# A change to a kernel

A Trainium2 kernel in raw Bass. Each change is traced through the code before it is run; then its result is given, and at the end why.

## The inputs

The reference program's inputs, by name, type and shape:

~~~text
x: float32 [2, 512, 128]
ctx_768: float32 [2, 154, 96]
mask_1x1xSxS2_bk0: bool [1, 1, 512, 154]
L0_xattn_ln_gamma: float32 [128]
L0_xattn_ln_beta: float32 [128]
L0_xattn_Wq: float32 [128, 1024]
L0_xattn_Wkv: float32 [96, 2048]
L0_xattn_Wo: float32 [1024, 128]
L0_xattn_bo: float32 [128]
L0_ffn_gate_w: float32 [8, 128]
L0_ffn_up_w: float32 [8, 128, 128]
L0_ffn_up_b: float32 [8, 128]
L0_ffn_down_w: float32 [8, 128, 128]
L0_ffn_down_b: float32 [8, 128]
L0_ffn_sh_up_w: float32 [128, 128]
L0_ffn_sh_up_b: float32 [128]
L0_ffn_sh_down_w: float32 [128, 128]
L0_ffn_sh_down_b: float32 [128]
L1_xattn_Wq: float32 [128, 512]
L1_xattn_Wk: float32 [96, 512]
L1_xattn_Wv: float32 [96, 512]
L1_xattn_Wo: float32 [512, 128]
L1_xattn_bo: float32 [128]
L1_ffn_Wq: float32 [128, 128]
L1_ffn_Wk: float32 [128, 128]
L1_ffn_Wv: float32 [128, 128]
L1_ffn_Wo: float32 [128, 128]
L1_ffn_g1: float32 [128]
L1_ffn_b1: float32 [128]
L1_ffn_g2: float32 [128]
L1_ffn_b2: float32 [128]
L1_ffn_Wg: float32 [128, 8]
L1_ffn_W1: float32 [8, 128, 64]
L1_ffn_W2: float32 [8, 64, 128]
~~~

## The kernel

This version passes the check below. Parts that the changes do not touch are left out, as marked.

~~~python
import struct
from contextlib import ExitStack
import concourse.bass as bass
from concourse import mybir
F32 = mybir.dt.float32
BF16 = mybir.dt.bfloat16
U32 = mybir.dt.uint32
ALU = mybir.AluOpType
ACT = mybir.ActivationFunctionType
AX = mybir.AxisListType
P = 128
EPS = 1e-5
MINUS_ONES = struct.unpack("<f", bytes([0x80, 0xBF] * 2))[0]
BLOCKED = -float(2.0 ** 100)
def build(nc, t, out):
    B, S, D = t["x"].shape
    _, T, C = t["ctx_768"].shape
    QT = S // P
    R = T - P
    STRIP = 32
    G4 = 4
    DH = 64
    H0 = t["L0_xattn_Wq"].shape[1] // DH
    H1 = t["L1_xattn_Wq"].shape[1] // DH
    E = t["L0_ffn_up_w"].shape[0]
    HS, DS = 16, 8
    XSCALE = float(DH) ** -0.5
    SSCALE = float(DS) ** -0.5
    EH = t["L1_ffn_W1"].shape[2]
    CHUNKS = [(c, min(P, G4 * T - c), list(range(c // T, (min(c + P, G4 * T) - 1) // T + 1)))
              for c in range(0, G4 * T, P)]
    BLOCKS = [(k, h) for k, (_, _, hs) in enumerate(CHUNKS) for h in hs]
    FIRST = [BLOCKS.index((k, hs[0])) for k, (_, _, hs) in enumerate(CHUNKS)]
    assert (B, S, D, DH, QT) == (2, 512, 128, 64, 4) and R <= STRIP and HS * DS == D and 2 * EH == P
    ctx = ExitStack()
    with ctx:
        def sb(name, shape, dt=F32):
            return ctx.enter_context(nc.sbuf_tensor(name, shape, dt))
        def sem(name):
            return ctx.enter_context(nc.semaphore(name))
        class Room:
            def __init__(self, tensor):
                self.tensor, self.used = tensor, 0
            def take(self, n, dt=F32):
                v = self.tensor[:, self.used:self.used + n]
                self.used += n
                return v if dt is F32 else v.bitcast(dt)
        NPT = 16
        PT = sb("PT", [P, NPT, S])
        m = Room(PT[:, 10:NPT, :].rearrange("p c s -> p (c s)"))
        x = sb("x", [P, B, QT, D])
        OT_ = sb("OT", [P, (H0 // 2 + 1) * S])
        xh = sb("xh", [P, B, QT, D])
        xT = sb("xT", [P, B, S])
        ident = sb("ident", [P, P])
        identb = sb("identb", [P, P], BF16)
        rows = sb("rows", [16, P])
        cols = sb("cols", [P, 16])
        bo = sb("bo", [P, 3, D])
        mhalf = sb("mhalf", [P, 16])
        stats = sb("stats", [P, B, QT, 6])
        mv = sb("mv", [P, B, QT, 2])
        ve = sb("ve", [P, B, QT])
        rstd = sb("rstd", [P, B, QT])
        v2 = sb("v2", [P, B, QT])
        r2 = sb("r2", [P, B, QT])
        ctxm = m.take(B * C).rearrange("p (b c) -> p b c", b=B)
        ctxr = m.take(B * C).rearrange("p (b c) -> p b c", b=B)[0:STRIP]
        ctxT = m.take(B * G4 * T).rearrange("p (b r k) -> p b r k", b=B, r=G4)
        masku = m.take(QT * T // 4, mybir.dt.uint8).rearrange("p (q k) -> p q k", q=QT)
        maskb = m.take(QT * T // 2, BF16).rearrange("p (q k) -> p q k", q=QT)
        Wqk = m.take(2 * D).rearrange("p (i d) -> p i d", i=2)
        maskf = OT_[:, 0:QT * T].rearrange("p (q k) -> p q k", q=QT)
        allow = sb("allow", [P, QT, 4])
        own = sb("own", [P, len(BLOCKS)])
        class Layer:
            pass
        xa = []
        for n, H in enumerate((H0, H1)):
            a = Layer()
            a.n, a.H, a.G = n, H, H // G4
            words = H * DH + H // 2 * D + H // 2 * B * T + 2 * 2 * S
            words += B * H // G4 * len(BLOCKS) * DH
            if n == 0:
                self_words = (B + 3 + 2 + B * HS // 4 + B * HS // 4) * S
                words = max(words + 2 * (E + 1) * P, self_words) + B * QT * HS * STRIP
            a.words = words
            a.space = sb(f"space{n}", [P, words])
            m = Room(a.space)
            a.Wk = sb(f"Wk{n}", [P, H * DH])
            a.Wv = sb(f"Wv{n}", [P, H * DH])
            a.Wq = m.take(H * DH)
            a.Wo = m.take(H // 2 * D).rearrange("p (c d) -> p c d", d=D)
            a.KT = m.take(H // 2 * B * T).rearrange("p (c b k) -> p c b k", c=H // 2, b=B)
            a.QT = m.take(2 * 2 * S).rearrange("p (u c s) -> p u c s", u=2, c=2)
            a.VB = m.take(B * a.G * len(BLOCKS) * DH).rearrange("p (b g k d) -> p b g k d", b=B, g=a.G, d=DH)
            if n == 0:
                upw = m.take((E + 1) * P).rearrange("p (e h) -> p e h", h=P)
                dnw = m.take((E + 1) * D).rearrange("p (e d) -> p e d", d=D)
            xa.append(a)
        OT = OT_[:, :].rearrange("p (c s) -> p c s", s=S)
        spare = sb("spare", [P, 2 * QT * G4 * DH])
        PQ_SLOTS = 6
        first_slots = PT[:, 5:10, :].rearrange("p c s -> p (c s)")
        def pq(n, u, q):
            i = (QT * u + q) % PQ_SLOTS
            w = G4 * T
            return first_slots[:, i * w:(i + 1) * w] if i < 4 else spare[:, (i - 4) * w:(i - 3) * w]
        def hidden(n, b):
            if n == b:
                return PT[:, 0:E + 1, :]
            return OT if n == 0 else OT[:, B:, :]
# ... lines 113 to 132 left out
        iota = sb("iota", [P, E])
        iotai = sb("iotai", [P, E], mybir.dt.int32)
        oh = sb("oh", [P, B, QT, 2, E])
        comb = sb("comb", [P, B, QT, E])
# ... lines 137 to 141 left out
        m = Room(xa[0].space)
        y = m.take(B * QT * D).rearrange("p (b q d) -> p b q d", b=B, q=QT)
        qk = [[m.take(S // 2, BF16) for _ in range(3)] for _ in range(2)]
        qkr = m.take(2 * S).rearrange("p (i s) -> p i s", i=2)
        stackq = [m.take(HS // 2 * S // 2, BF16).rearrange("p (c s) -> p c s", s=S) for _ in range(B)]
        stackk = [m.take(HS // 2 * S // 2, BF16).rearrange("p (c s) -> p c s", s=S) for _ in range(B)]
        TERMS = 6 * DS
        wide_v = QT * HS * STRIP
        m.used = xa[0].words - B * wide_v
        VS = [m.take(wide_v) for _ in range(B)]
        VS = [v.rearrange("p (q h d) -> p q h d", q=QT, h=HS) for v in VS]
        m = Room(spare)
        OS = m.take(2 * S).rearrange("p (i s) -> p i s", i=2)
        On = m.take(QT * HS * DS).rearrange("p (q h d) -> p q h d", q=QT, h=HS)
        zs = sb("zs", [P, 2, QT, G4])
        scratch = nc.dram_tensor("parts_scratch", [B, 2, 6, P, S], BF16).ap()
        pS = [ctx.enter_context(nc.psum_tensor(f"pS{i}", [P, 1024], F32)) for i in range(2)]
        pT = [ctx.enter_context(nc.psum_tensor(f"pT{i}", [P, 512], F32)) for i in range(2)]
        pC = [ctx.enter_context(nc.psum_tensor(f"pC{i}", [P, 512], F32)) for i in range(2)]
        BANK = {f"{r}{i}": b[i] for r, b in (("S", pS), ("T", pT), ("C", pC)) for i in range(2)}
        FULL = {n: sem(f"{n}_full") for n in BANK}
        FREE = {n: sem(f"{n}_free") for n in BANK}
        RING = {"S": ("S0", "S1"), "T": ("T0", "T1"), "C": ("C0", "C1"), "W": ("T0", "T1", "C1"), "A": ("C0",)}
        uses = {r: 0 for r in RING}
        turns = {n: 0 for n in BANK}
        at = {}
        W = {k: sem(f"ld_{k}") for k in ("x0", "x1", "ctx", "rows", "mask", "Wq0", "Wk0", "Wv0", "Wo0", "bo", "gate",
                                         "upw", "dnw", "Wq1", "Wk1", "Wv1", "Wo1", "Wg", "Ws", "W1", "W2")}
        ident_ready = sem("ident_ready")
        consts = sem("consts")
        ctx_ready = sem("ctx_ready")
        ctx_pads = sem("ctx_pads")
        wv_pads = sem("wv_pads")
        p_ready = sem("p_ready")
        nm_ready = sem("nm_ready")
        stats_ready = sem("stats_ready")
        rstd_ready = sem("rstd_ready")
        xh_ready = sem("xh_ready")
        xb_ready = sem("xb_ready")
        mask_ready = sem("mask_ready")
        allow_ready = sem("allow_ready")
        mp_ready = sem("mp_ready")
        lg_ready = sem("lg_ready")
        ex_ready = sem("ex_ready")
        rounded = [sem("q_rounded"), sem("k_rounded")]
        thirds = [sem("q_thirds"), sem("k_thirds")]
        cparts_ready = sem("cparts_ready")
        kpads_ready = sem("kpads_ready")
# ... lines 190 to 195 left out
        stored = sem("stored")
        chain = {e: sem(f"{e}_chain") for e in ("dve", "act", "pool")}
        links = dict.fromkeys(chain, 0)
        block = ctx.enter_context(nc.Block())
        units = [[(b, g) for b in range(B) for g in range(H // G4)] for H in (H0, H1, HS)]
        AHEAD = units[1].index((1, H1 // G4 - 1))
        PARKS = (3, 4)
        STACK_LOADS = 4
        def filled(eng, key):
            bank, turn = at[key]
            eng.wait_ge(FULL[bank], turn + 1)
            return BANK[bank]
        def freed(key):
            return FREE[at[key][0]]
        def taken(eng, key):
            eng.wait_ge(freed(key), at[key][1] + 1)
        def link(eng, name, ins):
            links[name] += 1
            ins.then_inc(chain[name], 1)
            eng.wait_ge(chain[name], links[name])
        @block.tensor
        def _(pe):
            mm = nc.tensor.matmul
            tr = nc.tensor.transpose
            def claim(ring, key):
                bank = RING[ring][uses[ring] % len(RING[ring])]
                assert key not in at, key
                at[key] = (bank, turns[bank])
                if turns[bank]:
                    pe.wait_ge(FREE[bank], turns[bank])
                uses[ring] += 1
                turns[bank] += 1
                return BANK[bank]
            def warm(ring, count):
                bank = RING[ring][uses[ring] % len(RING[ring])]
                if turns[bank]:
                    pe.wait_ge(FREE[bank], turns[bank])
                for _ in range(count):
                    mm(BANK[bank][:, 0:S].rearrange("p (q k) -> p q k", q=QT), identb[:, :],
                       identb[:, :].unsqueeze(1).broadcast_to([P, QT, P]), start=True, stop=True)
            def full(key):
                return FULL[at[key][0]]
            def xt(stage, b, ring="C"):
                pe.wait_ge(xh_ready, stage * B + b + 1)
                ps = claim(ring, ("xT", stage, b))
                for q in range(QT):
                    last = tr(ps[:, q * P:(q + 1) * P], xh[:, b, q, :], ident[:, :])
                last.then_inc(full(("xT", stage, b)), 1)
            def context():
                pe.wait_ge(ident_ready, 1)
                pe.wait_ge(W["ctx"], 32)
                ps = claim("T", "ctxT")
                for b in range(B):
                    tr(ps[0:C, b * T:b * T + P], ctxm[:, b, :], ident[:, :])
                    last = tr(ps[0:C, b * T + P:(b + 1) * T], ctxr[0:R, b, :], ident[0:R, 0:R])
                last.then_inc(full("ctxT"), 1)
            def columns():
                pe.wait_ge(W["rows"], 16 * 8)
                ps = claim("C", "cols")
                tr(ps[:, 0:15], rows[0:15, :], ident[0:15, 0:15]).then_inc(full("cols"), 1)
                pe.wait_ge(W["gate"], 16)
                ps = claim("C", "gateT")
                tr(ps[:, 0:E], gwr[:, :], ident[0:E, 0:E]).then_inc(full("gateT"), 1)
            def keysT(a):
                n = a.n
                pe.wait_ge(W[f"Wk{n}"], 16)
                pe.wait_ge(ctx_ready, 1)
                pe.wait_ge(ctx_pads, n + 1)
                for c in range(a.H // 2):
                    ps = claim("C", ("kT", n, c))
                    mm(ps[:, 0:B * T].rearrange("p (b k) -> p b k", b=B), a.Wk[:, c * P:(c + 1) * P],
                       ctxT[:, :, 0, :], start=True, stop=True).then_inc(full(("kT", n, c)), 1)
            def queries(a, u):
                n, uu = a.n, units[a.n]
# ... lines 270 to 276 left out
                for c in range(2):
                    ps = claim("T", ("q", n, u, c))
                    mm(ps[:, :], a.Wq[:, (2 * g + c) * P:(2 * g + c + 1) * P], xT[:, b, :],
                       start=True, stop=True).then_inc(full(("q", n, u, c)), 1)
            def context_values(a, b, ks):
                n = a.n
                if b == 0 and ks[0] == 0:
                    pe.wait_ge(W[f"Wv{n}"], 16)
                    pe.wait_ge(wv_pads, n + 1)
                    taken(pe, "ctxT")
                wv = a.Wv[:, :].rearrange("c (g j d) -> c g j d", j=G4, d=DH)
                for k in ks:
                    c0, size, hs = CHUNKS[k]
                    ps = claim("C", ("v", n, b, k))
                    o = ps[0:size, 0:a.G * len(hs) * DH].rearrange("p (g j d) -> p g j d", g=a.G, d=DH)
                    mm(o, ctxT[:, b, :, :].rearrange("c r k -> c (r k)")[:, c0:c0 + size],
                       wv[:, :, hs[0]:hs[-1] + 1, :], start=True, stop=True).then_inc(full(("v", n, b, k)), 1)
            def scores(a, u, q):
                n, uu = a.n, units[a.n]
                if u == len(uu):
                    return
                b, g = uu[u]
                if q == 0:
                    if n == 0 and u == 0:
                        pe.wait_ge(mask_ready, 1)
                    for i in range(2):
                        taken(pe, ("kT", n, 2 * g + i))
                        taken(pe, ("q", n, u, i))
                ps = claim("S", ("s", n, u, q))
                if n == 0:
                    for e in range(2):
                        mm(ps[:, 512 * e:512 * e + 2 * T].rearrange("p (j k) -> p j k", j=2),
                           identb[:, :], maskb[:, q, :].unsqueeze(1).broadcast_to([P, 2, T]),
                           start=True, stop=False, skip_group_check=True)
                for i in range(2):
                    for e in range(2):
                        r = slice(DH * e, DH * (e + 1))
                        last = mm(ps[:, 512 * e + T * i:512 * e + T * (i + 1)], a.QT[r, u % 2, i, q * P:(q + 1) * P],
                                  a.KT[r, 2 * g + i, b, :], start=(n == 1), stop=True, skip_group_check=True)
                last.then_inc(full(("s", n, u, q)), 1)
            def cross(a, ahead=None):
                n, uu = a.n, units[a.n]
                def turn(u):
                    pe.wait_ge(p_ready, QT * (n * len(units[0]) + u + 1))
                    for k, (c0, size, hs) in enumerate(CHUNKS):
                        ps = claim("TTCTC"[k], ("pt", n, u, k))
                        for q in range(QT):
                            last = tr(ps[0:size, q * P:(q + 1) * P], pq(n, u, q)[:, c0:c0 + size], ident[:, :])
                        last.then_inc(full(("pt", n, u, k)), 1)
                def values(u, c):
                    b, g = uu[u]
                    pair = {2 * c, 2 * c + 1}
# ... lines 329 to 332 left out
                    ps = claim("C", ("o", n, u, c))
                    parts_ = sorted(((k, sorted(pair & set(hs))) for k, (_, _, hs) in enumerate(CHUNKS)
                                     if pair & set(hs)), key=lambda e: -len(e[1]))
                    for i, (k, hs) in enumerate(parts_):
                        size, block = CHUNKS[k][1], BLOCKS.index((k, hs[0]))
                        last = mm(ps[DH * (hs[0] - 2 * c):DH * (hs[-1] - 2 * c + 1), :],
                                  a.VB[0:size, b, g, block:block + len(hs), :].rearrange("p j d -> p (j d)"),
                                  PT[0:size, k, :], start=(i == 0), stop=(i == len(parts_) - 1),
                                  skip_group_check=True)
                    last.then_inc(full(("o", n, u, c)), 1)
                def project(u):
                    b, g = uu[u]
                    pe.wait_ge(W[f"Wo{n}"], 16)
                    taken(pe, ("o", n, u, 1))
                    ps = claim("C", ("proj", n, b))
                    for q in range(QT):
                        for c in range(a.H // 2):
                            last = mm(ps[:, q * D:(q + 1) * D], OT[:, c, q * P:(q + 1) * P], a.Wo[:, c, :],
                                      start=(c == 0), stop=(c == a.H // 2 - 1))
                    last.then_inc(full(("proj", n, b)), 1)
# ... lines 353 to 387 left out
            def gate(n, b, ring="C"):
                taken(pe, ("xT", 1 + 3 * n, b))
                if n == 0:
                    taken(pe, "gateT")
                else:
                    pe.wait_ge(W["Wg"], 16)
                ps = claim(ring, ("gate", n, b))
                for q in range(QT):
                    last = mm(ps[:, q * E:(q + 1) * E], xT[:, b, q * P:(q + 1) * P],
                              gateT[:, :] if n == 0 else Wg[:, :], start=True, stop=True)
                last.then_inc(full(("gate", n, b)), 1)
            def up(n, b, e):
                if e == 0:
                    pe.wait_ge(W["upw"] if n == 0 else W["W1"], 32 if n == 0 else 16)
                if n == 0:
                    ps = claim("T", ("up", n, b, e))
                    last = mm(ps[:, :], upw[:, e, :], xT[:, b, :], start=True, stop=True)
                else:
                    ps = claim("S", ("up", n, b, e))
                    for i in range(2):
                        w = W1[:, 4 * e + 2 * i:4 * e + 2 * i + 2, :].rearrange("p e h -> p (e h)")
                        last = mm(ps[:, S * i:S * (i + 1)], w, xT[:, b, :], start=True, stop=True)
                last.then_inc(full(("up", n, b, e)), 1)
            def weight_rows(n, b, ring="C"):
                pe.wait_ge(cparts_ready, B * n + b + 1)
                ps = claim(ring, ("cT", n, b))
                for q in range(QT):
                    last = tr(ps[0:3 * E, q * 64:(q + 1) * 64].bitcast(BF16),
                              cparts[:, b, q, :, :].rearrange("p a e -> p (a e)"), identb[:, :])
                last.then_inc(full(("cT", n, b)), 1)
                if n == 0:
                    ps = claim("C", ("combT", b))
                    for q in range(QT):
                        last = tr(ps[0:E, q * P:(q + 1) * P], comb[:, b, q, :], ident[:, :])
                    last.then_inc(full(("combT", b)), 1)
# ... lines 423 to 519 left out
            def self_in(b):
# ... lines 521 to 524 left out
                for i in range(2):
                    ps = claim("C", ("qk", b, i))
                    mm(ps[:, :], Wqk[:, i, :], xT[:, b, :],
                       start=True, stop=True).then_inc(full(("qk", b, i)), 1)
                ps = claim("C", ("vs", b))
                for q in range(QT):
# ... lines 531 to 533 left out
            def self_attention():
# ... lines 535 to 550 left out
                def values(u, kt, pv):
                    b, g = uu[u]
                    taken(pe, ("sst", u, kt, G4 - 1))
                    for j in range(G4):
                        last = mm(pv[STRIP * j:STRIP * (j + 1), :], VS[b][:, kt, G4 * g + j, :],
                                  PT[:, (4 * kt + j) % NPT, :], start=(kt == 0), stop=(kt == QT - 1))
                    last.then_inc(full(("spv", u)) if kt == QT - 1 else p_used, 1)
                def maxima(u):
                    pe.wait_ge(mp_ready, u + 1)
                    ps = claim("W", ("smT", u))
                    for q in range(QT):
                        last = tr(ps[0:8, q * 64:(q + 1) * 64].bitcast(BF16),
                                  mparts[:, u % 2, q, :, :].rearrange("p a h -> p (a h)"), identb[:, :])
                    last.then_inc(full(("smT", u)), 1)
                def back(u):
                    taken(pe, ("spv", u))
                    ps = claim("A", ("sO", u))
                    for q in range(QT):
                        last = tr(ps[:, q * P:(q + 1) * P], OS[:, u % 2, q * P:(q + 1) * P], ident[:, :])
                    last.then_inc(full(("sO", u)), 1)
                def row_outT(b):
                    taken(pe, ("sO", b * G + G - 1))
                    ps = claim("W", ("onT", b))
                    for q in range(QT):
                        last = tr(ps[:, q * P:(q + 1) * P], On[:, q, :, :].rearrange("p h d -> p (h d)"), ident[:, :])
                    last.then_inc(full(("onT", b)), 1)
                def row_project(b):
                    taken(pe, ("onT", b))
                    ps = claim("S", ("sproj", b))
                    for q in range(QT):
                        last = mm(ps[:, q * D:(q + 1) * D], OT[:, b, q * P:(q + 1) * P], Ws[:, 3, :],
                                  start=True, stop=True)
                    last.then_inc(full(("sproj", b)), 1)
# ... lines 584 to 594 left out
                for u in range(len(uu)):
# ... lines 596 to 599 left out
                    for kt in range(QT):
                        for j in range(G4):
                            c, r = (G4 * g + j) // 2, slice(64 * (j % 2), 64 * (j % 2) + TERMS + 2)
                            ps = claim("W", ("sst", u, kt, j))
                            mm(ps[:, :], stackk[b][r, c, kt * P:(kt + 1) * P], stackq[b][r, c, :],
                               start=True, stop=True).then_inc(full(("sst", u, kt, j)), 1)
                            if j == 1:
                                score_pair()
# ... lines 608 to 642 left out
        def _(act):
            A = nc.scalar
            cp = A.copy
            def xt(stage, b):
                ps = filled(act, ("xT", stage, b))
                if stage in (0, 3, 4):
                    c = {0: 0, 3: 2, 4: 4}[stage]
                    if (stage, b) == (0, 0):
                        taken(act, "cols")
                    A.activation(xT[:, b, :], ps[:, :], ACT.Identity, bias=cols[:, c + 1:c + 2],
                                 scale=cols[:, c:c + 1]).then_inc(freed(("xT", stage, b)), 1)
                else:
                    cp(xT[:, b, :], ps[:, :]).then_inc(freed(("xT", stage, b)), 1)
            def keysT(a):
                for c in range(0, a.H // 2, 2):
                    ps = filled(act, ("kT", a.n, c))
                    A.activation(a.KT[:, c, :, :].rearrange("p b k -> p (b k)"), ps[:, 0:B * T], ACT.Copy,
                                 scale=XSCALE).then_inc(freed(("kT", a.n, c)), 1)
            def queries(a, u):
                if u >= len(units[a.n]):
                    return
                b, g = units[a.n][u]
                if g == 0:
                    xt(2 * a.n, b)
                    if (a.n, u) == (0, 0):
                        context_values(a, 0, (4,))
                ps = filled(act, ("q", a.n, u, 0))
                cp(a.QT[:, u % 2, 0, :], ps[:, :]).then_inc(freed(("q", a.n, u, 0)), 1)
            def context_values(a, b, ks):
                n = a.n
                for k in ks:
                    c0, size, hs = CHUNKS[k]
                    ps = filled(act, ("v", n, b, k))
                    v = ps[0:size, 0:a.G * len(hs) * DH].rearrange("p (g j d) -> p g j d", g=a.G, d=DH)
                    for j in range(len(hs)):
                        last = A.activation(a.VB[0:size, b, :, FIRST[k] + j, 0:DH], v[:, :, j, :], ACT.Copy,
                                            scale=own[0:size, FIRST[k] + j:FIRST[k] + j + 1])
                    last.then_inc(freed(("v", n, b, k)), 1)
# ... lines 681 to 698 left out
                def copy_chunk(u, k):
                    size = CHUNKS[k][1]
                    ps = filled(act, ("pt", n, u, k))
                    cp(PT[0:size, k, :], ps[0:size, :]).then_inc(freed(("pt", n, u, k)), 1)
                def outputs(u, c):
                    ps = filled(act, ("o", n, u, c))
                    cp(OT[:, 2 * uu[u][1] + c, :], ps[:, :]).then_inc(freed(("o", n, u, c)), 1)
                def exponentials(u, q0, q1):
                    if u == len(uu):
                        return
                    for q in range(q0, q1):
                        ps = filled(act, ("s", n, u, q))
                        act.wait_ge(nm_ready, QT * (n * len(units[0]) + u) + q + 1)
                        for j in range(G4):
                            c = 512 * (j % 2) + T * (j // 2)
                            last = A.activation(pq(n, u, q)[:, j * T:(j + 1) * T], ps[:, c:c + T], ACT.Exp,
                                                bias=nm[:, u % 2, q, j:j + 1],
                                                accum_out=z[:, u % 2, q, j:j + 1])
                        last.then_inc(freed(("s", n, u, q)), 1)
# ... lines 718 to 745 left out
            def gate(n, b):
                act.wait_ge(lg_ready, B * n + b + 1)
                A.activation(ex[:, b, :, :], ex[:, b, :, :], ACT.Exp).then_inc(ex_ready, 1)
            def up(n, b, e):
                ps = filled(act, ("up", n, b, e))
                if n == 0:
                    A.activation(hidden(n, b)[:, e, :], ps[:, :], ACT.Silu, bias=cols[:, 6 + e:7 + e]).then_inc(freed(("up", n, b, e)), 1)
                else:
                    A.activation(hidden(n, b)[:, 2 * e:2 * e + 2, :].rearrange("p e s -> p (e s)"), ps[:, :],
                                 ACT.Relu).then_inc(freed(("up", n, b, e)), 1)
            def weight_rows(n, b):
                ps = filled(act, ("cT", n, b))
                cp(cT[:, b, :], ps[0:3 * E, 0:256].bitcast(BF16)).then_inc(freed(("cT", n, b)), 1)
                if n == 0:
                    ps = filled(act, ("combT", b))
                    cp(combT[:, b, :], ps[0:E, :]).then_inc(freed(("combT", b)), 1)
            def ffn0():
                for b in range(B):
                    xt(1, b)
                    if b == 1:
                        gate(0, 0)
                        gate(0, 1)
                    for e in range(E + 1):
                        up(0, b, e)
                weight_rows(0, 0)
                weight_rows(0, 1)
                queries(xa[1], 0)
            def ffn1_first(u, kt):
                u -= len(units[2]) - 3
                if (u, kt) == (0, 0):
                    xt(4, 0)
                if (u, kt) == (0, 2):
                    up(1, 0, 0)
                if (u, kt) == (0, 3):
                    gate(1, 0)
                    up(1, 0, 1)
                if (u, kt) == (1, 1):
                    weight_rows(1, 0)
            def ffn1_last():
                xt(4, 1)
                gate(1, 1)
                for e in range(2):
                    up(1, 1, e)
                weight_rows(1, 1)
            def self_attention():
                uu, G = units[2], HS // G4
                def maxima(u):
                    ps = filled(act, ("smT", u))
                    if u >= 2:
                        act.wait_ge(mrow_ready, 16 * 4 * (u - 1))
                    cp(mT[:, u % 2, :], ps[0:8, 0:256].bitcast(BF16)).then_inc(freed(("smT", u)), 1)
                def back(u):
                    ps = filled(act, ("spv", u))
                    cp(OS[:, u % 2, :], ps[:, :]).then_inc(freed(("spv", u)), 1)
                def row_outT(b):
                    ps = filled(act, ("onT", b))
                    cp(OT[:, b, :], ps[:, :]).then_inc(freed(("onT", b)), 1)
# ... lines 803 to 826 left out
            act.dma_start(ctxr[0:R, :, :], t["ctx_768"][:, P:T, :].rearrange("b k c -> k b c")).then_inc(W["ctx"], 16)
            act.dma_start(xa[0].Wk[0:C, :], t["L0_xattn_Wkv"][:, 0:H0 * DH]).then_inc(W["Wk0"], 16)
            act.dma_start(xa[0].Wv[0:C, :], t["L0_xattn_Wkv"][:, H0 * DH:2 * H0 * DH]).then_inc(W["Wv0"], 16)
            ps = filled(act, "ctxT")
            rows_ = ps[0:C, 0:B * T].rearrange("c (b k) -> c b k", b=B)
            cp(ctxT[0:C, :, 0, :], rows_).then_inc(ctx_ready, 1)
            cp(ctxT[0:C, :, 1:G4, :], rows_.unsqueeze(2).broadcast_to([C, B, G4 - 1, T])).then_inc(freed("ctxT"), 1)
            keysT(xa[0])
            ps = filled(act, "cols")
# ... lines 836 to 844 left out
        def _(dve):
            V = nc.vector
            tt = V.tensor_tensor
            def seq(ins):
                link(dve, "dve", ins)
            def statistics(stage, b):
                src = y if stage == 4 else x
                if stage == 0:
                    dve.wait_ge(W[f"x{b}"], 16)
                for q in range(QT):
                    ins = V.bn_stats(stats[:, b, q, :], src[:, b, q, :])
                seq(ins)
                for q in range(QT):
                    ins = V.bn_aggr(mv[:, b, q, :], stats[:, b, q, :])
                ins.then_inc(stats_ready, 1)
# ... lines 860 to 872 left out
            def keysT(a, cs):
                for c in cs:
                    ps = filled(dve, ("kT", a.n, c))
                    V.tensor_scalar(a.KT[:, c, :, :].rearrange("p b k -> p (b k)"), ps[:, 0:B * T], XSCALE, None,
                                    ALU.mult).then_inc(freed(("kT", a.n, c)), 1)
            def queries(a, u):
                if u >= len(units[a.n]):
                    return
                ps = filled(dve, ("q", a.n, u, 1))
                V.tensor_copy(a.QT[:, u % 2, 1, :], ps[:, :]).then_inc(freed(("q", a.n, u, 1)), 1)
            def context_values(a, b, ks):
                for k in ks:
                    c0, size, hs = CHUNKS[k]
                    ps = filled(dve, ("v", a.n, b, k))
                    v = ps[0:size, 0:a.G * len(hs) * DH].rearrange("p (g j d) -> p g j d", g=a.G, d=DH)
                    for j in range(len(hs)):
                        ins = V.tensor_scalar(a.VB[0:size, b, :, FIRST[k] + j, 0:DH], v[:, :, j, :],
                                              own[0:size, FIRST[k] + j:FIRST[k] + j + 1], None, ALU.mult)
                    ins.then_inc(freed(("v", a.n, b, k)), 1)
            def self_in(b):
                for k in range(2):
                    for i in range(2):
                        dve.wait_ge(rounded[i], 2 * b + k + 1)
                        if k == 0:
                            src = filled(dve, ("qk", b, i))[:, :]
                            tt(qkr[:, i, :], src, qk[i][0], ALU.subtract).then_inc(freed(("qk", b, i)), 1)
                        else:
                            if b:
                                dve.wait_ge(parked[i], 16 * PARKS[i])
                            tt(qk[i][2], qkr[:, i, :], qk[i][1], ALU.subtract).then_inc(thirds[i], 1)
            def maxima(a, u, q0, q1):
                n, uu = a.n, units[a.n]
                if u == len(uu):
                    return
                for q in range(q0, q1):
                    ps = filled(dve, ("s", n, u, q))
                    V.tensor_reduce(nm[:, u % 2, q, :],
                                    ps[:, :].rearrange("p (e k) -> p e k", e=2)[:, :, 0:2 * T].rearrange(
                                        "p e (i k) -> p i e k", i=2), AX.X, ALU.max, negate=True)\
                        .then_inc(nm_ready, 1)
            def cross(a, ahead=None):
                n, uu = a.n, units[a.n]
                def copy_chunk(u, k):
                    size = CHUNKS[k][1]
                    ps = filled(dve, ("pt", n, u, k))
                    V.tensor_copy(PT[0:size, k, :], ps[0:size, :]).then_inc(freed(("pt", n, u, k)), 1)
                def divide(u, q):
                    if u == len(uu):
                        return
                    taken(dve, ("s", n, u, q))
                    r = rz[:, u % 2, q, :]
                    seq(V.reciprocal(r, z[:, u % 2, q, :]))
                    o = pq(n, u, q).rearrange("p (j k) -> p j k", j=G4)
                    tt(o, o, r.unsqueeze(2).broadcast_to([P, G4, T]), ALU.mult).then_inc(p_ready, 1)
                def project(b):
                    dve.wait_ge(xb_ready, B * 2 * n + b + 1)
                    ps = filled(dve, ("proj", n, b))
                    row = x[:, b, :, :].rearrange("p q d -> p (q d)")
                    tt(row, ps[:, :], row, ALU.add).then_inc(freed(("proj", n, b)), 1)
                    taken(dve, ("proj", n, b))
                    statistics(2 * n + 1, b)
# ... lines 934 to 977 left out
            def logits(n, b):
                l = lg[:, b, :, :]
                ps = filled(dve, ("gate", n, b))
                V.tensor_copy(l.rearrange("p q e -> p (q e)"), ps[:, 0:QT * E]).then_inc(freed(("gate", n, b)), 1)
                taken(dve, ("gate", n, b))
                seq(V.tensor_reduce(g1[:, b, :, 0], l, AX.X, ALU.max))
                tt(ex[:, b, :, :], l, g1[:, b, :, 0:1].broadcast_to([P, QT, E]), ALU.subtract).then_inc(lg_ready, 1)
            def gate(n, b):
                e_, z = ex[:, b, :, :], g1[:, b, :, 1:2]
# ... lines 987 to 1020 left out
            def weights(n, b, e):
                ps = filled(dve, ("cb", n, b, e))
                if e == 0:
                    ups = E + 1 if n == 0 else 2
                    taken(dve, ("up", n, b, ups - 1))
                    taken(dve, ("up", n, b, ups - 2))
                h = hidden(n, b)[:, e, :] if n == 0 else \
                    hidden(n, b)[:, 2 * e:2 * e + 2, :].rearrange("p e s -> p (e s)")
                tt(h, h, ps[:, :], ALU.mult).then_inc(freed(("cb", n, b, e)), 1)
            def downs(n, b):
                dve.wait_ge(xb_ready, B * (1 + 2 * n) + b + 1)
                ps = filled(dve, ("dn", n, b))
                row = x[:, b, :, :].rearrange("p q d -> p (q d)")
                tt(row, row, ps[:, 0:S], ALU.add).then_inc(freed(("dn", n, b)), 1)
            def ffn0():
                logits(0, 0)
# ... lines 1037 to 1054 left out
            def ffn1_first(u, kt):
                u -= len(units[2]) - 3
                if (u, kt) == (0, 1):
                    logits(1, 0)
                if (u, kt) == (0, 3):
                    gate(1, 0)
                if u == 1 and kt >= 2:
                    weights(1, 0, kt - 2)
                if (u, kt) == (2, 3):
                    downs(1, 0)
            def ffn1_last():
                logits(1, 1)
                gate(1, 1)
                for e in range(2):
                    weights(1, 1, e)
                downs(1, 1)
            def self_attention():
                uu, G = units[2], HS // G4
                pairs = iter([(u, k) for u in range(len(uu)) for k in range(8)])
                def maxima(count):
                    for _ in range(count):
                        u, k = next(pairs, (None, None))
                        if u is None:
                            return
                        ps = filled(dve, ("ss", u, k))
                        j = 2 * (k % 2)
                        V.tensor_reduce(mx[:, u % 2, k // 2, j:j + 2], ps[:, :].rearrange("p (i k) -> p i k", i=2),
                                        AX.X, ALU.max).then_inc(freed(("ss", u, k)), 1)
                def back(u):
                    b, g = uu[u]
                    ps = filled(dve, ("sO", u))
                    v = ps[:, :].rearrange("p (q j d) -> p q j d", q=QT, j=G4)
                    z = zs[:, u % 2, :, :]
                    seq(V.reciprocal(z, v[:, :, :, DS]))
                    tt(On[:, :, G4 * g:G4 * (g + 1), :], v[:, :, :, 0:DS],
                       z.unsqueeze(3).broadcast_to([P, QT, G4, DS]), ALU.mult).then_inc(freed(("sO", u)), 1)
                def row_project(b):
                    ps = filled(dve, ("sproj", b))
                    row = y[:, b, :, :].rearrange("p q d -> p (q d)")
                    tt(row, ps[:, 0:S], row, ALU.add).then_inc(freed(("sproj", b)), 1)
                    taken(dve, ("sproj", b))
                    statistics(4, b)
# ... lines 1097 to 1101 left out
                for u in range(len(uu)):
                    b, g = uu[u]
                    for kt in range(QT):
                        maxima(1)
                        if kt == 0 and u:
                            back(u - 1)
                        maxima(1)
                        if u and g == 0 and kt == 2:
                            row_project(b - 1)
                        if u and g == 0 and kt == 3:
                            normalise(4, b - 1)
                        ffn1_first(u, kt)
                back(len(uu) - 1)
                row_project(B - 1)
                normalise(4, B - 1)
            seq(V.memset(ctxT[C:P, :, :, :], 0.0))
            V.memset(xa[0].Wk[C:P, :], 0.0).then_inc(ctx_pads, 1)
            statistics(0, 0)
            dve.wait_ge(W["mask"], 16)
            V.tensor_scalar(maskb[:, :, :], masku[:, :, :], -BLOCKED, BLOCKED, ALU.mult, ALU.add)\
                .then_inc(mask_ready, 1)
            seq(V.tensor_copy(maskf[:, :, :], masku[:, :, :]))
            seq(V.tensor_reduce(allow[:, :, 0], maskf[:, :, :], AX.X, ALU.add))
            seq(V.reciprocal(allow[:, :, 1], allow[:, :, 0]))
            V.tensor_scalar(allow[:, :, 2], allow[:, :, 1], 0.0, None, ALU.mult).then_inc(allow_ready, 1)
            keysT(xa[0], (1, 3))
            normalise(0, 0)
            keysT(xa[0], (5, 7))
            dve.wait_ge(consts, 1)
            context_values(xa[0], 0, (1, 3))
            queries(xa[0], 0)
            statistics(0, 1)
            cross(xa[0])
            ffn0()
            cross(xa[1], ahead=AHEAD)
            self_attention()
            ffn1_last()
        @block.gpsimd
        def _(pool):
            G = nc.gpsimd
            def seq(ins):
                link(pool, "pool", ins)
            for m in (ident, identb):
                seq(G.memset(m[:, :], 0.0))
            seq(G.affine_select(out=identb[:, :], in_=identb[:, :], compare_op=ALU.not_equal, fill=1.0, base=0,
                                pattern=[[-1, P]], channel_multiplier=1))
            G.affine_select(out=ident[:, :], in_=ident[:, :], compare_op=ALU.not_equal, fill=1.0, base=0,
                            pattern=[[-1, P]], channel_multiplier=1).then_inc(ident_ready, 1)
            pool.wait_ge(ident_ready, 1)
            G.memset(xa[0].Wv[C:P, :], 0.0).then_inc(wv_pads, 1)
            pool.wait_ge(wv_pads, 1)
            seq(G.memset(mhalf[:, :], -0.5))
            seq(G.memset(own[:, :], 1.0))
            for i, (k, h) in enumerate(BLOCKS):
                c0 = CHUNKS[k][0]
                for base, sign in ((c0 - T * h, 1), (T * (h + 1) - 1 - c0, -1)):
                    if base >= (0 if sign > 0 else CHUNKS[k][1] - 1):
                        continue
                    seq(G.affine_select(out=own[:, i:i + 1], in_=own[:, i:i + 1], compare_op=ALU.is_ge, fill=0.0,
                                        base=base, pattern=[[0, 1]], channel_multiplier=sign))
            G.memset(v2[:, :, :], 0.0).then_inc(consts, 1)
            pool.wait_ge(consts, 1)
            def norm(stage, b):
                pool.wait_ge(stats_ready, B * stage + b + 1)
                half = mhalf[:, 0:QT]
                twice = stage in (0, 3)
                seq(G.tensor_scalar(ve[:, b, :], mv[:, b, :, 1], EPS, None, ALU.add))
                ins = G.tensor_tensor(rstd[:, b, :], ve[:, b, :], half, ALU.pow)
                if twice:
                    seq(ins)
                    seq(G.tensor_tensor(v2[:, b, :], mv[:, b, :, 1], rstd[:, b, :], ALU.mult))
                    seq(G.tensor_tensor(v2[:, b, :], v2[:, b, :], rstd[:, b, :], ALU.mult))
                    seq(G.tensor_scalar(v2[:, b, :], v2[:, b, :], EPS, None, ALU.add))
                    ins = G.tensor_tensor(r2[:, b, :], v2[:, b, :], half, ALU.pow)
                    if stage == 0:
                        seq(ins)
                        ins = G.tensor_tensor(r2[:, b, :], r2[:, b, :], rstd[:, b, :], ALU.mult)
                ins.then_inc(rstd_ready, 1)
            def add_bias(stage, b):
                pool.wait_ge(xh_ready, B * stage + b + 1)
                if stage == 0 and b == 0:
                    pool.wait_ge(W["bo"], 48)
                o = x[:, b, :, :]
                if stage == 0:
                    pool.wait_ge(allow_ready, 1)
                    seq(G.tensor_tensor(o, o, allow[:, :, 2].unsqueeze(2).broadcast_to([P, QT, D]), ALU.add))
                G.tensor_tensor(o, o, bo[:, stage, :].unsqueeze(1).broadcast_to([P, QT, D]), ALU.add)\
                    .then_inc(xb_ready, 1)
            def expert_selections():
                for c in (H0 // 2 - 2, H0 // 2 - 1):
                    taken(pool, ("kT", 0, c))
                seq(G.memset(selc[:, :, :], 0.0))
                for part in range(3):
                    seq(G.affine_select(out=selc[:, :, :], in_=selc[:, :, :], compare_op=ALU.not_equal, fill=1.0,
                                        base=-E * part, pattern=[[-1, E], [0, P]], channel_multiplier=1))
                seq(G.iota(iotai[:, :], pattern=[[1, E]], base=0, channel_multiplier=0))
                G.tensor_copy(iota[:, :], iotai[:, :]).then_inc(consts, 1)
                pool.wait_ge(consts, 2)
            norm(0, 0)
            norm(0, 1)
            pool.wait_ge(rstd_ready, B)
            for b in range(B):
                seq(G.memset(VS[b][:, :, :, DS:STRIP], 0.0))
                G.memset(VS[b][:, :, :, DS:DS + 1], 1.0).then_inc(vpads_ready, 1)
                pool.wait_ge(vpads_ready, b + 1)
            G.memset(xa[1].Wk[C:P, :], 0.0).then_inc(ctx_pads, 1)
            G.memset(xa[1].Wv[C:P, :], 0.0).then_inc(wv_pads, 1)
            pool.wait_ge(ctx_pads, 2)
            pool.wait_ge(wv_pads, 2)
            add_bias(0, 0)
            add_bias(0, 1)
            pool.wait_ge(xb_ready, B)
            expert_selections()
            pool.wait_ge(W["Ws"], 64)
            for i in range(2):
                G.tensor_copy(Wqk[:, i, :].rearrange("p (d par c) -> p c par d", d=DS, par=2),
                              Ws[:, i, :].rearrange("p (c par d) -> p c par d", par=2, d=DS)).then_inc(wqk_ready, 1)
                pool.wait_ge(wqk_ready, i + 1)
            for stage in (1, 2):
                for b in range(B):
                    norm(stage, b)
                    add_bias(stage, b)
            pool.wait_ge(xb_ready, 3 * B)
            for b in range(B):
                r = slice(32, 64)
                seq(G.memset(stackk[b][r, :, :].bitcast(F32), MINUS_ONES))
                r = slice(96, 128)
                G.memset(stackk[b][r, :, :].bitcast(F32), MINUS_ONES).then_inc(kpads_ready, 1)
                pool.wait_ge(kpads_ready, b + 1)
            def parts(u):
                taken(pool, ("ss", u, 7))
                m, r = mx[:, u % 2, :, :], mr[:, u % 2, :, :]
                hi, lo = (mparts[:, u % 2, :, a, :] for a in range(2))
                seq(G.tensor_copy(hi, m))
                seq(G.tensor_tensor(r, m, hi, ALU.subtract))
                G.tensor_copy(lo, r).then_inc(mp_ready, 1)
            norm(3, 0)
            norm(3, 1)
            pool.wait_ge(rstd_ready, 4 * B)
            per = len(units[2]) // B
            for b in range(B):
                for u in range(b * per + 2 * b, min((b + 1) * per + 2, B * per)):
                    parts(u)
                norm(4, b)
                pool.wait_ge(xh_ready, B * 4 + b + 1)
                G.tensor_tensor(x[:, b, :, :], x[:, b, :, :], y[:, b, :, :], ALU.add).then_inc(xb_ready, 1)
        @block.sync
        def _(sp):
            def load(dst, src, name):
                sp.dma_start(dst, src).then_inc(W[name], 16)
            def row(v):
                return v.rearrange("(a d) -> a d", a=1)
            load(x[:, 0, :, :], t["x"][0].rearrange("(q p) d -> p q d", p=P), "x0")
            load(masku[:, :, :], t["mask_1x1xSxS2_bk0"][0, 0].rearrange("(q p) k -> p q k", p=P), "mask")
            for i, k in enumerate(("L0_xattn_ln_gamma", "L0_xattn_ln_beta", "L1_ffn_g1", "L1_ffn_b1",
                                   "L1_ffn_g2", "L1_ffn_b2")):
                load(rows[i:i + 1, :], row(t[k]), "rows")
            load(rows[6:14, :], t["L0_ffn_up_b"], "rows")
            load(rows[14:15, :], row(t["L0_ffn_sh_up_b"]), "rows")
            load(gwr[:, :], t["L0_ffn_gate_w"], "gate")
            load(xa[0].Wq[:, :], t["L0_xattn_Wq"], "Wq0")
            load(x[:, 1, :, :], t["x"][1].rearrange("(q p) d -> p q d", p=P), "x1")
            for i, k in enumerate(("L0_xattn_bo", "L0_ffn_sh_down_b", "L1_xattn_bo")):
                load(bo[:, i, :], t[k].partition_broadcast(P), "bo")
            load(xa[0].Wo[:, :, :], t["L0_xattn_Wo"].rearrange("(c p) d -> p c d", p=P), "Wo0")
            load(xa[1].Wq[:, :], t["L1_xattn_Wq"], "Wq1")
            load(xa[1].Wk[0:C, :], t["L1_xattn_Wk"], "Wk1")
            load(xa[1].Wv[0:C, :], t["L1_xattn_Wv"], "Wv1")
            load(upw[:, 0:E, :], t["L0_ffn_up_w"].rearrange("e d h -> d e h"), "upw")
            load(upw[:, E, :], t["L0_ffn_sh_up_w"], "upw")
            load(dnw[:, 0:E, :], t["L0_ffn_down_w"].rearrange("e h d -> h e d"), "dnw")
            load(dnw[:, E, :], t["L0_ffn_sh_down_w"], "dnw")
            load(dnb[:, :], t["L0_ffn_down_b"], "dnw")
            load(xa[1].Wo[:, :, :], t["L1_xattn_Wo"].rearrange("(c p) d -> p c d", p=P), "Wo1")
            for i, k in enumerate(("Wq", "Wk", "Wv", "Wo")):
                load(Ws[:, i, :], t[f"L1_ffn_{k}"], "Ws")
            load(Wg[:, :], t["L1_ffn_Wg"], "Wg")
            load(W1[:, :, :], t["L1_ffn_W1"].rearrange("e d h -> d e h"), "W1")
            load(W2[:, :, :], t["L1_ffn_W2"].rearrange("(c i) h d -> (i h) c d", i=2), "W2")
            def fill_stacks(b):
                for i in range(2):
                    copies = (((0, slice(0, 3)), (1, slice(3, 5)), (2, slice(5, 6))),
                              ((0, slice(0, 4, 3)), (0, slice(5, 6)), (1, slice(1, 5, 3)), (2, slice(2, 3))))[i]
                    for j, to in copies:
                        sp.wait_ge(rounded[i] if j < 2 else thirds[i], (2 * b + j if j < 2 else b) + 1)
                        dst = scratch[b, i, to].rearrange("r p s -> p r s")
                        src = qk[i][j].unsqueeze(1).broadcast_to([P, dst.shape[1], S])
                        sp.dma_start(dst, src).then_inc(parked[i], 16)
                for i in range(2):
# ... lines 1291 to 1298 left out
            def fill_maxima(u):
                b, g = units[2][u]
                taken(sp, ("smT", u))
                for part in range(2):
                    for pair in range(2):
                        m0 = G4 * part + 2 * pair
                        sp.dma_start(stackq[b][48 + part:P:64, 2 * g + pair, :], mT[m0:m0 + 2, u % 2, :])\
                            .then_inc(mrow_ready, 16)
# ... lines 1307 to 1315 left out
_INS = ["x", "ctx_768", "mask_1x1xSxS2_bk0", "L0_xattn_ln_gamma", "L0_xattn_ln_beta", "L0_xattn_Wq",
# ... lines 1317 to 1321 left out
def kernel(**inputs):
# ... lines 1323 to 1328 left out
    for name in _INS:
        a = _np.ascontiguousarray(inputs[name])
        arrays[f"in_{name}_dram"] = a
        aps[name] = nc.dram_tensor(f"in_{name}_dram", a.shape, _mybir.dt.from_np(a.dtype),
                                   kind="ExternalInput").ap()
    shape = inputs["x"].shape
    out = nc.dram_tensor("out_0_dram", shape, _mybir.dt.float32, kind="ExternalOutput").ap()
# ... lines 1336 to 1339 left out
~~~

## The check

Each version is built for the chip and then run in the instruction-level simulator with its race detector on. The run must end, and the outputs must be finite and agree with the reference within bounds. A version can fail by a data race, a semaphore race, a deadlock, NaN or inf, wrong values, a read of memory that it has not written, or a refusal by the build. The simulator fills memory that was never written with NaN and refuses most reads of bytes that still belong to an earlier tile.

## Change 1, to the kernel above

~~~diff
--- before.py
+++ after.py
@@ -54,6 +54,7 @@
         xT = sb("xT", [P, B, S])
         ident = sb("ident", [P, P])
         identb = sb("identb", [P, P], BF16)
+        swapb = sb("swapb", [P, P], BF16)
         rows = sb("rows", [16, P])
         cols = sb("cols", [P, 16])
         bo = sb("bo", [P, 3, D])
@@ -67,8 +68,8 @@
         ctxm = m.take(B * C).rearrange("p (b c) -> p b c", b=B)
         ctxr = m.take(B * C).rearrange("p (b c) -> p b c", b=B)[0:STRIP]
         ctxT = m.take(B * G4 * T).rearrange("p (b r k) -> p b r k", b=B, r=G4)
-        masku = m.take(QT * T // 4, mybir.dt.uint8).rearrange("p (q k) -> p q k", q=QT)
-        maskb = m.take(QT * T // 2, BF16).rearrange("p (q k) -> p q k", q=QT)
+        masku = m.take(QT * T // 2, mybir.dt.uint8).rearrange("p (w q k) -> p w q k", w=2, q=QT)
+        maskb = m.take(QT * T, BF16).rearrange("p (w q k) -> p w q k", w=2, q=QT)
         Wqk = m.take(2 * D).rearrange("p (i d) -> p i d", i=2)
         maskf = OT_[:, 0:QT * T].rearrange("p (q k) -> p q k", q=QT)
         allow = sb("allow", [P, QT, 4])
@@ -168,6 +169,7 @@
         W = {k: sem(f"ld_{k}") for k in ("x0", "x1", "ctx", "rows", "mask", "Wq0", "Wk0", "Wv0", "Wo0", "bo", "gate",
                                          "upw", "dnw", "Wq1", "Wk1", "Wv1", "Wo1", "Wg", "Ws", "W1", "W2")}
         ident_ready = sem("ident_ready")
+        swap_ready = sem("swap_ready")
         consts = sem("consts")
         ctx_ready = sem("ctx_ready")
         ctx_pads = sem("ctx_pads")
@@ -299,15 +301,18 @@
                 if q == 0:
                     if n == 0 and u == 0:
                         pe.wait_ge(mask_ready, 1)
+                        pe.wait_ge(swap_ready, 1)
                     for i in range(2):
                         taken(pe, ("kT", n, 2 * g + i))
                         taken(pe, ("q", n, u, i))
                 ps = claim("S", ("s", n, u, q))
                 if n == 0:
-                    for e in range(2):
-                        mm(ps[:, 512 * e:512 * e + 2 * T].rearrange("p (j k) -> p j k", j=2),
-                           identb[:, :], maskb[:, q, :].unsqueeze(1).broadcast_to([P, 2, T]),
-                           start=True, stop=False, skip_group_check=True)
+                    for w, one in enumerate((identb, swapb)):
+                        for e in range(2):
+                            r = slice(DH * e, DH * (e + 1))
+                            mm(ps[:, 512 * e:512 * e + 2 * T].rearrange("p (j k) -> p j k", j=2),
+                               one[r, :], maskb[r, w, q, :].unsqueeze(1).broadcast_to([DH, 2, T]),
+                               start=(w == 0), stop=False, skip_group_check=True)
                 for i in range(2):
                     for e in range(2):
                         r = slice(DH * e, DH * (e + 1))
@@ -1117,10 +1122,10 @@
             seq(V.memset(ctxT[C:P, :, :, :], 0.0))
             V.memset(xa[0].Wk[C:P, :], 0.0).then_inc(ctx_pads, 1)
             statistics(0, 0)
-            dve.wait_ge(W["mask"], 16)
-            V.tensor_scalar(maskb[:, :, :], masku[:, :, :], -BLOCKED, BLOCKED, ALU.mult, ALU.add)\
+            dve.wait_ge(W["mask"], 48)
+            V.tensor_scalar(maskb[:, :, :, :], masku[:, :, :, :], -BLOCKED, BLOCKED, ALU.mult, ALU.add)\
                 .then_inc(mask_ready, 1)
-            seq(V.tensor_copy(maskf[:, :, :], masku[:, :, :]))
+            seq(V.tensor_copy(maskf[:, :, :], masku[:, 0, :, :]))
             seq(V.tensor_reduce(allow[:, :, 0], maskf[:, :, :], AX.X, ALU.add))
             seq(V.reciprocal(allow[:, :, 1], allow[:, :, 0]))
             V.tensor_scalar(allow[:, :, 2], allow[:, :, 1], 0.0, None, ALU.mult).then_inc(allow_ready, 1)
@@ -1150,6 +1155,12 @@
             pool.wait_ge(ident_ready, 1)
             G.memset(xa[0].Wv[C:P, :], 0.0).then_inc(wv_pads, 1)
             pool.wait_ge(wv_pads, 1)
+            seq(G.memset(swapb[:, :], 0.0))
+            seq(G.affine_select(out=swapb[:, :], in_=swapb[:, :], compare_op=ALU.not_equal, fill=1.0, base=DH,
+                                pattern=[[-1, P]], channel_multiplier=1))
+            G.affine_select(out=swapb[:, :], in_=swapb[:, :], compare_op=ALU.not_equal, fill=1.0, base=-DH,
+                            pattern=[[-1, P]], channel_multiplier=1).then_inc(swap_ready, 1)
+            pool.wait_ge(swap_ready, 1)
             seq(G.memset(mhalf[:, :], -0.5))
             seq(G.memset(own[:, :], 1.0))
             for i, (k, h) in enumerate(BLOCKS):
@@ -1252,7 +1263,10 @@
             def row(v):
                 return v.rearrange("(a d) -> a d", a=1)
             load(x[:, 0, :, :], t["x"][0].rearrange("(q p) d -> p q d", p=P), "x0")
-            load(masku[:, :, :], t["mask_1x1xSxS2_bk0"][0, 0].rearrange("(q p) k -> p q k", p=P), "mask")
+            mask = t["mask_1x1xSxS2_bk0"][0, 0].rearrange("(q p) k -> p q k", p=P)
+            load(masku[:, 0, :, :], mask, "mask")
+            for e in range(2):
+                load(masku[DH * e:DH * (e + 1), 1, :, :], mask[DH * (1 - e):DH * (2 - e), :, :], "mask")
             for i, k in enumerate(("L0_xattn_ln_gamma", "L0_xattn_ln_beta", "L1_ffn_g1", "L1_ffn_b1",
                                    "L1_ffn_g2", "L1_ffn_b2")):
                 load(rows[i:i + 1, :], row(t[k]), "rows")
~~~

### Trace

1. The diff, hunk by hunk.
- New SBUF tensor `swapb` [128, 128] bf16.
- `masku` doubles to `QT*T//2` words and `maskb` to `QT*T` words, both with a new axis w=2, in the `Room` over `PT[:, 10:16, :]`; `Wqk` moves up.
- New semaphore `swap_ready`.
- `scores`: PE waits on `swap_ready`; the two K=128 mask matmuls become four K=64 ones into the two banks of `pS`.
- DVE: the `W["mask"]` wait goes from 16 to 48; the convert covers both w; `maskf` reads w=0.
- Pool: memset and two `affine_select` build `swapb`.
- SP: three mask loads in place of one.

2. Sizes. B=2, QT=4, G4=4. `turn` indexes `"TTCTC"[k]` and `context_values` uses k=4, so there are 5 chunks and 512 < 4T ≤ 640. `R <= STRIP` also gives T ≤ 160. So T lies in 129..160. `first_slots` holds 2560 words for 4 slots of 4T, which again gives T ≤ 160. C is at most 128; the memset of `ctxT[C:P]` indicates C < 128.

3. Does the Room still fit? It holds 6×512 = 3072 words. Old use: 2C + 2C + 8T + T + 2T + 256 = 4C + 11T + 256. New use: 4C + 8T + 2T + 4T + 256 = 4C + 14T + 256.
- T=160: 2496 + 4C, fits for C ≤ 144, so for every legal C. At C=128 it is 3008.
- T=144, C=96: 2656.
The worst case is 3008 ≤ 3072, so the last slice stays inside. The rearranges divide: `masku` has 2T words = 8T bytes = 2×4×T, and `maskb` has 4T words = 8T bf16 = 2×4×T.

4. Does the move of `Wqk` expose it to a writer? Slot k of `PT` beyond 10 is written by the self-attention probabilities, `(4*kt+j) % NPT`. `Wqk` is written by Pool after `W["Ws"]` and read by PE in `self_in`. It stays within slots 10..15 and overlaps none of the other Room members, since `take` hands out disjoint ranges. At T=144, C=96 it moves from words 1968..2224 (slots 13, 14) to 2400..2656 (slots 14, 15). The score matmuls `sst` read `stackq`/`stackk`, which derive from the `qk` results for row b. For b=0 the probabilities could overwrite `Wqk` before `self_in(1)` reads it, whichever slot holds it, because one unit writes all 16 slots over kt=0..3. The call order is in lines left out. A later slot is written no earlier than the old one within a unit, so the move adds no exposure. `hidden` uses slots 0..E, `first_slots` 5..9, chunks 0..4; none of these changed.

5. SBUF total. `swapb` adds 256 bytes per partition. Lines 113 to 132 are not given, so the total cannot be formed; the growth is small.

6. Contents of `swapb`. The identity uses `base=0, pattern=[[-1,P]], channel_multiplier=1`, with the fill where p − j = 0. With `base=DH` the fill lands where 64 + p − j = 0, so j = p+64 for p in 0..63. With `base=-DH` it lands at j = p−64 for p in 64..127. The second select keeps the first's ones: at (p, p+64) its value is −128, not equal to zero, so the input passes through. The memset and first select are closed by `seq`, the second by `then_inc(swap_ready, 1)` and `pool.wait_ge(swap_ready, 1)`. All 128×128 elements are written by the memset before any read. One increment exists, and both waiters ask for 1.

7. The loads. `masku[:,0]` is the mask. For e=0, `masku[0:64,1]` takes `mask[64:128]`; for e=1, `masku[64:128,1]` takes `mask[0:64]`. All bytes of both halves are written, on disjoint ranges. Three DMAs of 16 make 48, and DVE waits for 48. The Trainium skill, "DMA: Bandwidth & Descriptors", warns that a partial count on a shared semaphore proves nothing; 48 is the full total, and the printed code has no other waiter on `W["mask"]`. Dtype is uint8 on both sides, as before.

8. Values of the four matmuls, out = lhsT.T @ rhs, out[m] = Σ_k lhsT[k,m]·rhs[k].
- w=0, e=0, bank 0: `identb[0:64,:]` gives rows 0..63 = mask rows 0..63, rows 64..127 = 0.
- w=0, e=1, bank 1: `identb[64:128,:]` gives rows 64..127 = mask rows 64..127, rows 0..63 = 0.
- w=1, e=0, bank 0: `swapb[k, k+64]` sends `maskb[k,1]` = mask row k+64 to out row k+64.
- w=1, e=1, bank 1: `swapb[k, k−64]` sends `maskb[k,1]` = mask row k−64 to out row k−64.
Each bank ends with the full mask. The values are 0 or −2^100, finite in bf16, and products with zero add zero. The sum equals the old one exactly.

9. Accumulation flags. `start=(w == 0)` is set once per bank, on a write of all 128 partitions over columns 0..2T (at most 320 of 512). The Trainium skill, "PSUM — Partial Sum Buffer", says the first flag clears only the bits of the bank holding the output, so the e=1 start leaves bank 0 alone. The w=1 matmuls and the score matmuls (`start=(n == 1)`, false for n=0) then add onto set bits at columns 0..2T. For n=1 nothing changed.

10. Can two row tiles write one bank together? The same page says writes from different row tiles to one bank collide unless synchronised. Bank 0 now receives w0e0, w1e0, score i0e0 and i1e0, all with operands starting at partition 0, K=64. Bank 1 receives the four e=1 matmuls, all at partition 64. Each bank has a single row tile within a turn. Both operands of each new matmul use the same `r`, so the tile position matches, at 0 or 64. Across turns, trips (u0,q0) S0, (u0,q1) S1, (u0,q2) S0 and onward reuse a tensor only after `pe.wait_ge(FREE[bank], turns[bank])` in `claim`, met by ACT's last exponential. `last.then_inc(full(...))` is still on the final score matmul, and matmuls complete in program order.

11. Ordering of inputs. `maskb` is guarded by `mask_ready` and `swapb` by `swap_ready`, both at (n=0, u=0, q=0), before the first mask matmul. `identb` is finished by `seq` before the select that raises `ident_ready`, which PE awaits in `context`. The DVE copy of `masku[:,0]` follows the wait for 48.

12. Deadlock? Pool reaches the `swapb` block after waiting only on its own `ident_ready`, `wv_pads` and chain counts, so `swap_ready` rises without any other engine. The extra `seq` calls advance `links["pool"]` at trace time, together with their increments. The SP loads wait on nothing. One more semaphore is small against the 256 on the core, of which some are reserved.

13. Weighing. No fault was found in the printed lines. The riskiest new access is the set of K=64 matmuls from two row tiles into `pS`, closed by `r = slice(DH * e, ...)` pairing with column offset `512 * e`, one row tile per bank. Next is the Room size, bounded at 3008 of 3072 words. The remaining unknowns are the SBUF total with 256 more bytes and the omitted order around `Wqk`. The forecast is a pass.

Verdict before the run: it passes the check (chance of passing: 88 in 100).

### Result

The version passed the check. It also gave the right result on a Trainium2 chip.

## Why change 1 passed

A near version failed with a data race:

~~~text
PsumBankConflict: PSUM bank conflict (core 0): PE WRITE(pS0) and the earlier PE WRITE(pS0) both use PSUM bank 0, partitions 0-31, and nothing orders them: the earlier instruction is PE instruction #27 and engine PE is only synchronized with PE instructions through #25. PSUM collision: two Tensor Engine matmuls from different row tiles (stationary operands at SBUF partitions 0 and 64, tiling mode 64x128) write the same PSUM bank quadrant (partitions 0-127 and 0-127) without ordering. The PE array runs different row tiles of one tiling mode concurrently; on trn2 this is NRT error 1004 (PSUM_COLLISION) at 4 or more fp32 columns per matmul and silently wrong sums at 1-2 columns.
[cut]
~~~

From that version to this one (the hunks that bear on the fault; 7 others are left out):

~~~diff
--- before.py
+++ after.py
@@ -305,9 +308,10 @@
                 ps = claim("S", ("s", n, u, q))
                 if n == 0:
-                    for e, half in ((0, 0), (1, 1), (0, 1), (1, 0)):
-                        r = slice(DH * half, DH * (half + 1))
-                        mm(ps[:, 512 * e:512 * e + 2 * T].rearrange("p (j k) -> p j k", j=2),
-                           identb[r, :], maskb[r, q, :].unsqueeze(1).broadcast_to([DH, 2, T]),
-                           start=(e == half), stop=False, skip_group_check=True)
+                    for w, one in enumerate((identb, swapb)):
+                        for e in range(2):
+                            r = slice(DH * e, DH * (e + 1))
+                            mm(ps[:, 512 * e:512 * e + 2 * T].rearrange("p (j k) -> p j k", j=2),
+                               one[r, :], maskb[r, w, q, :].unsqueeze(1).broadcast_to([DH, 2, T]),
+                               start=(w == 0), stop=False, skip_group_check=True)
                 for i in range(2):
                     for e in range(2):
~~~

The easiest place to break was the four K=64 mask matmuls into `pS`. The Trainium skill, "PSUM — Partial Sum Buffer", states that matmuls from different row tiles must not write one bank at the same time, and the near version's message gives the same rule.

The near version looped over `(0, 0), (1, 1), (0, 1), (1, 0)` and took `r` from `half`, the bank from `e`. Bank 0 received `(0, 0)` with operands at partition 0 and `(0, 1)` at partition 64, with no wait between them. That is likely the pair in the message: two writes to `pS0` bank 0, "stationary operands at SBUF partitions 0 and 64".

Here `r = slice(DH * e, DH * (e + 1))` and the column offset `512 * e` share one index. Bank 0 gets only partition-0 operands and bank 1 only partition-64 operands. The other half of the mask is reached through `swapb[r, :]` and `maskb[r, 1, q, :]`, still inside `r`. The score matmuls that follow already pair `r` with `512 * e`, which is what protects them in the passing kernel.

`start=(w == 0)` opens each bank once, over all 128 partitions. The near version on a chip: not run.

The trace in hindsight. Step 10 decided it, pairing each bank with one row tile; steps 8 and 9 closed values and flags.

Step 6's "at (p, p+64) its value is −128, not equal to zero" is right, since −64 + p − (p+64) = −128. Step 4 could not show when `self_in(1)` reads `Wqk`, because that call order is in lines left out, and it said so.

Step 5 could not form the SBUF total. The pass settles both doubts: the 256 extra bytes fit, and the moved `Wqk` gave right values, also on the chip.

To carry over. When a K=128 matmul is split into K=64 halves, list for each PSUM bank the start partition of every matmul's operands between two waits; a bank quadrant that receives both 0 and 64 from matmuls of one tiling mode, with nothing ordering them, collides.
